# Correlation-weighted context attention, rotary attention layers and a quantised feed-forward stage

A Trainium2 kernel in raw Bass, and a series of changes to it. Each change is traced through the code, then its result is given.

The kernel works on 16 batch items in four groups of `NB` = 4, with one program per engine and semaphores as the only order between them. A first loop over the groups normalises the tokens, transforms them and the context, and fills four columns of `spec` per group; a single stage then turns `spec` into delay weights, which SP stores to DRAM. A second loop over the groups runs the two attention layers and the later feed-forward, with PE filling eight PSUM banks in the fixed order of `psum_order`. `Banks` orders PE against the readers through one `filled` and one `freed` semaphore per bank, and `Signal` and `Chain` order many of this loop's remaining hand-overs, most of the DVE's own read-after-write steps and Pool's. SP loads the next group ahead and stores `x4` at the end of each group.

## The inputs

The reference program's inputs, by name, type and shape:

~~~text
x: float32 [16, 128, 128]
ctx_1024: float32 [16, 77, 128]
L0_xattn_Wq: float32 [128, 128]
L0_xattn_bq: float32 [128]
L0_xattn_Wk: float32 [128, 128]
L0_xattn_bk: float32 [128]
L0_xattn_Wv: float32 [128, 128]
L0_xattn_bv: float32 [128]
L0_xattn_Wo: float32 [128, 128]
L0_xattn_bo: float32 [128]
L0_ffn_wqkv: float32 [2, 128, 1536]
L0_ffn_q_scale: float32 [2, 64]
L0_ffn_k_scale: float32 [2, 64]
L0_ffn_wo: float32 [2, 512, 128]
L0_ffn_ln_g: float32 [2, 128]
L0_ffn_ln_b: float32 [2, 128]
L0_ffn_w1: float32 [2, 128, 682]
L0_ffn_b1: float32 [2, 682]
L0_ffn_w2: float32 [2, 341, 128]
L0_ffn_b2: float32 [2, 128]
L1_xattn_Wq_c: float32 [128, 128]
L1_xattn_bq_c: float32 [128]
L1_xattn_Wk_s: float32 [128, 128]
L1_xattn_bk_s: float32 [128]
L1_xattn_Wv_s: float32 [128, 128]
L1_xattn_bv_s: float32 [128]
L1_xattn_Wq_s: float32 [128, 128]
L1_xattn_bq_s: float32 [128]
L1_xattn_Wk_c: float32 [128, 128]
L1_xattn_bk_c: float32 [128]
L1_xattn_Wv_c: float32 [128, 128]
L1_xattn_bv_c: float32 [128]
L1_xattn_Wg: float32 [128, 256]
L1_xattn_bg: float32 [128]
L1_ffn_w1: float32 [512, 128]
L1_ffn_conv_w: float32 [512, 1, 3]
L1_ffn_conv_b: float32 [512]
L1_ffn_w2: float32 [128, 512]
~~~

## The kernel

This version passes the check below. Parts that the changes do not touch are left out, as marked.

~~~python
from contextlib import ExitStack
import numpy as np
import concourse.bass as bass
from concourse import mybir
F32 = mybir.dt.float32
BF16 = mybir.dt.bfloat16
ALU = mybir.AluOpType
ACT = mybir.ActivationFunctionType
AX = mybir.AxisListType
B, T, D, S = 16, 128, 128, 77
NB = 4
NG = B // NB
LAYERS, HEADS, DH = 2, 8, 64
HALF = HEADS // 2
INNER = HEADS * DH
HID = 341
HT = (128, 128, HID - 256)
DHID = 512
TOPK = int(2 * np.log(T))
MAGIC = 1.5 * 2.0 ** 23
NEG = -1.0e30
LN_EPS = 1e-5
CORR_SCALE = 1.0 / np.sqrt(D)
NBANKS = 8
CONST_COLS = {}
# ... lines 26 to 63 left out
CONST_WIDTH = max(b for _, b in CONST_COLS.values())
WEIGHTS = {"corr_w": 4 * 128, "corr_bv": 1, "lngb": 2 * LAYERS, "b1": LAYERS * 6, "cb": 7,
           "w1": LAYERS * 2 * HID, "q1": DHID, "q2": DHID, "cw": 8 * 128, "wqkv": LAYERS * 3 * INNER,
           "wo": LAYERS * 4 * 128, "w2": LAYERS * 3 * 128}
ROWS = {"bq": 128, "bk": 128, "conv_b": DHID, "bo": 128, "scales": 2 * LAYERS * DH, "conv_w": 3 * DHID}
def places(widths):
    ends = np.cumsum(list(widths.values()))
    return {name: (int(b) - w, int(b)) for (name, w), b in zip(widths.items(), ends)}
WEIGHT_AT, ROW_AT = places(WEIGHTS), places(ROWS)
def weight_array(i):
    a = np.zeros((128, sum(WEIGHTS.values())), np.float32)
    def put(name, at, block):
        at += WEIGHT_AT[name][0]
        a[0:block.shape[0], at:at + block.shape[1]] = block
# ... lines 78 to 103 left out
def row_array(i):
    return np.concatenate([i["L0_xattn_bq"], i["L0_xattn_bk"], i["L1_ffn_conv_b"], i["L0_xattn_bo"],
                           i["L0_ffn_q_scale"].reshape(-1), i["L0_ffn_k_scale"].reshape(-1),
                           i["L1_ffn_conv_w"][:, 0, :].T.reshape(-1)])[None, :]
class Signal:
    def __init__(self, sem, per_group, step=1):
        self.sem, self.per_group, self.step = sem, per_group * step, step
    def raised_by(self, ins):
        ins.then_inc(self.sem, self.step)
        return ins
    def wait(self, eng, g, n):
        eng.wait_ge(self.sem, g * self.per_group + n * self.step)
class Chain(Signal):
    def __init__(self, sem, per_group):
        super().__init__(sem, per_group)
        self.n = 0
    def link(self, eng, g, ins):
        self.n += 1
        self.raised_by(ins)
        self.wait(eng, g, self.n)
def psum_order():
    order = ["vprime", "agg"]
    for l in range(LAYERS):
        order.append(("yT", l))
        def qkv(b):
            return [("q", l, b), ("k", l, b), ("v", l, b)] if b < NB else []
        def turn(b):
            return [("qT", l, b), ("kT", l, b)] if b < NB else []
# ... lines 132 to 149 left out
            order.append(("hqT", b - 1))
    order += [("hqT", NB - 1), "ffn"]
    return order
class Banks:
    def __init__(self, tensors, filled, freed):
        self.tensors, self.filled, self.freed = tensors, filled, freed
        self.at = {name: n for n, name in enumerate(psum_order())}
        self.uses = [len(range(k, len(self.at), NBANKS)) for k in range(NBANKS)]
    def __getitem__(self, name):
        return self.tensors[self.at[name] % NBANKS]
    def wait_free(self, pe, g, name):
        k, n = self.at[name] % NBANKS, self.at[name] // NBANKS
        pe.wait_ge(self.freed[k], g * self.uses[k] + n)
    def fills(self, name, ins):
        ins.then_inc(self.filled[self.at[name] % NBANKS], 1)
    def wait_read(self, eng, g, name):
        k, n = self.at[name] % NBANKS, self.at[name] // NBANKS
        eng.wait_ge(self.freed[k], g * self.uses[k] + n + 1)
    def wait_filled(self, eng, g, name):
        k, n = self.at[name] % NBANKS, self.at[name] // NBANKS
        eng.wait_ge(self.filled[k], g * self.uses[k] + n + 1)
    def frees(self, name, ins):
        ins.then_inc(self.freed[self.at[name] % NBANKS], 1)
def xattn_ffn_stack_kernel(nc, x, ctx_in, ctxT_in, consts, weights, rows_in, out):
    stack = ExitStack()
    with stack:
        def sb(name, shape, dt=F32):
            return stack.enter_context(nc.sbuf_tensor(name, shape, dt))
        def sem(name):
            return stack.enter_context(nc.semaphore(name))
        cst = sb("cst", [128, CONST_WIDTH])
        def const(name, rows=128):
            a, b = CONST_COLS[name]
            return cst[0:rows, a:b]
        ident = const("ident")
        ident_b = sb("ident_b", [128, 128], BF16)
        mask_b = sb("mask_b", [128, HALF, 128], BF16)
        ones = sb("ones", [128, 128])
        first = WEIGHT_AT["q2"][1]
        late = sb("late_weights", [128, sum(WEIGHTS.values()) - first])
        early = sb("early_weights", [128, WEIGHT_AT["cb"][1]])
        def weight(name):
            a, b = WEIGHT_AT[name]
            return early[:, a:b] if b <= WEIGHT_AT["cb"][1] else late[:, a - first:b - first]
# ... lines 194 to 206 left out
        bias_f = sb("bias_f", [128, 2, 128])
        scales = sb("scales", [128, 2, LAYERS, DH])
        rope = sb("rope", [128, LAYERS, 2, 2, DH])
        w1g = sb("w1g", [128, LAYERS, 2 * HID])
        cbs = sb("cbs", [128, 3])
# ... lines 212 to 273 left out
        def within(tensor, at, shape, dt=F32):
            letters = "abcd"[:len(tensor.shape) - 1]
            flat = tensor[:, :] if len(tensor.shape) == 2 else \
                tensor[tuple([slice(None)] * len(tensor.shape))].rearrange(
                    f"p {' '.join(letters)} -> p ({' '.join(letters)})")
            size = int(np.prod(shape[1:]))
            flat = flat[0:shape[0], at:at + size]
            if len(shape) == 2:
                return flat
            letters = "abcd"[:len(shape) - 1]
            return flat.rearrange(f"p ({' '.join(letters)}) -> p {' '.join(letters)}",
                                  **{c: n for c, n in zip(letters, shape[1:])})
# ... lines 286 to 303 left out
        psum = [stack.enter_context(nc.psum_tensor(f"bank{k}", [128, 512], F32)) for k in range(NBANKS)]
        banks = Banks(psum, [sem(f"bank{k}_filled") for k in range(NBANKS)],
                      [sem(f"bank{k}_freed") for k in range(NBANKS)])
        delays = nc.dram_tensor("delay_weights", [B, 2 * 128], F32, kind="Internal").ap()
# ... lines 308 to 322 left out
        f_chain = Chain(sem("search_vector_steps"), 4)
        s_spec = sem("spectra_ready")
        s_corr = sem("correlation_ready")
        s_shift = sem("correlation_shift_ready")
# ... lines 327 to 348 left out
        silq_ready = Signal(sem("quantised_hidden_ready"), NB)
        x4_stored = Signal(sem("x4_stored"), 1, 16)
        steps = Chain(sem("vector_steps"), VECTOR_STEPS)
        pool_steps = Chain(sem("pool_steps"), POOL_STEPS)
# ... lines 353 to 356 left out
        def _(sp):
            def load(dst, src):
                sp.dma_start(dst, src).then_inc(w_loaded, 16)
                weight_loads[0] += 1
            sp.dma_start(cst[:, :], consts).then_inc(c_loaded, 16)
            def packed(name, last=None):
                return weights[:, WEIGHT_AT[name][0]:WEIGHT_AT[last or name][1]]
            def row(name):
                return rows_in[:, ROW_AT[name][0]:ROW_AT[name][1]]
            load(early[:, :], packed("corr_w", "cb"))
            load(corr_rows[:, :, :].rearrange("p a n -> p (a n)"), rows_in[:, 0:256])
            load(scales[:, :, :, :].rearrange("p a l d -> p (a l d)"), row("scales")[0].partition_broadcast(128))
            load(w1.rearrange("p l f -> p (l f)"), packed("w1"))
            load(q1, packed("q1"))
            load(q2, packed("q2"))
            load(conv_w.rearrange("p k c -> p (k c)"), row("conv_w")[0].partition_broadcast(128))
            load(conv_b[:, :], row("conv_b"))
            for b in range(NB):
                load(vprime[S:S + 1, b, :], row("bo"))
            load(late[:, :], packed("cw", "w2"))
            with sp.Fori(0, NG) as g:
                sp.wait_ge(f_spec, g)
                sp.dma_start(x0[:, :, :], x.rearrange("(g b) t d -> g t b d", b=NB)[g]).then_inc(f_loaded, 16)
                sp.dma_start(ctx[:, :, :], ctx_in.rearrange("(g b) t d -> g t b d", b=NB)[g]).then_inc(f_loaded, 16)
            sp.wait_ge(s_delay, 1)
            sp.dma_start(delays, delay_w[:, :, :].rearrange("b a t -> b (a t)")).then_inc(s_stored, 16)
            sp.wait_ge(s_stored, 16)
            def load_tokens(g):
                at_x, at_w = g[0], g[1]
                x_loaded.raised_by(sp.dma_start(
                    x0[:, :, :], bass.AP(x.tensor, at_x, [[D, T], [T * D, NB], [1, D]])))
                hank_loaded.raised_by(sp.dma_start(
                    hank[0:S, :, :], bass.AP(delays.tensor, at_w, [[1, S], [2 * T, NB], [1, T]])))
            def load_context(g):
                ctx_loaded.raised_by(sp.dma_start(
                    ctxT[:, :, :], bass.AP(ctxT_in.tensor, g[2], [[B * S, D], [S, NB], [1, S]])))
            def addresses(g, hold=lambda v: v):
                return hold(g * (NB * T * D)), hold(g * (NB * 2 * T) + T - S), hold(g * (NB * S))
            def turn(g, more):
                hold = sp.snap if more else (lambda v: v)
                here = addresses(g, hold)
                if more:
                    ahead = addresses(g + 1, hold)
                    banks.wait_read(sp, g, "agg")
                    load_tokens(ahead)
                for l in range(LAYERS):
                    for b in range(NB):
                        banks.wait_read(sp, g, ("wo", l, b))
                        shifted[b].raised_by(sp.dma_start(hs[:, b, 0:64], y1[:, b, 0:64]))
                        shifted[b].raised_by(sp.dma_start(hs[1:128, b, 64:128], y1[0:127, b, 64:128]))
                if more:
                    banks.wait_read(sp, g, "qs")
                    load_context(ahead)
                banks.wait_read(sp, g, "ffn")
                x4_stored.raised_by(sp.dma_start(
                    bass.AP(out.tensor, here[0], [[D, T], [T * D, NB], [1, D]]), x4[:, :, :]))
            load_tokens(addresses(0))
            load_context(addresses(0))
            with sp.Fori(0, NG - 1) as g:
                turn(g, True)
            turn(NG - 1, False)
            sp.wait_ge(x4_stored.sem, 16 * NG)
        @block.gpsimd
        def _(pool):
            pool.memset(minus_half[:, :], -0.5)
            pool.memset(ones[:, :], 1.0)
            pool.memset(ones3[:, :], 1.0)
            pool.memset(hank[:, :, :], 1.0)
            pool.memset(vx[:, :, :, :], 1.0)
            pool.memset(hid[:, 2, :], 1.0)
            pool.memset(yT[:, :, :], 0.0)
            pool.memset(hs[:, :, :], 0.0)
            pool.memset(ydT[:, :, :], 0.0).then_inc(pool_set, 1)
            def power(src, dst, raised, target):
                n = src.shape[1]
                return pool.tensor_tensor(dst, src, minus_half[:, 0:n], ALU.pow)
            pool.wait_ge(pool_set, 1)
            with pool.Fori(0, NG) as g:
                pool.wait_ge(f_var, g + 1)
                pool.tensor_tensor(rstd[:, :], vareps[:, :], minus_half[:, 0:NB], ALU.pow).then_inc(f_rstd, 1)
            with pool.Fori(0, NG) as g:
                def ln(n):
                    var_ready.wait(pool, g, n)
                    rstd_ready.raised_by(
                        pool.tensor_tensor(rstd[:, :], vareps[:, :], minus_half[:, 0:NB], ALU.pow))
                ln(1)
                for l in range(LAYERS):
                    for b in range(NB):
                        n, p = l * NB + b + 1, b % 2
                        ssq_ready.wait(pool, g, n)
                        pool_steps.link(pool, g, pool.tensor_tensor(
                            rnorm[:, p, :], ssqc[:, p, :], minus_half[:, :], ALU.pow))
                        banks.wait_read(pool, g, ("k", l, b))
                        pool_steps.link(pool, g, pool.tensor_tensor(
                            t_sum[:, :], t_cos[:, p, :, :].rearrange("p a f -> p (a f)"),
                            t_sin[:, p, :, :].rearrange("p a f -> p (a f)"), ALU.add))
                        if b >= 2:
                            banks.wait_read(pool, g, ("kT", l, b - 2))
                        qk_ready.raised_by(pool.tensor_tensor(
                            qk[:, p, :, :].rearrange("p a (h d) -> p (a h) d", h=HEADS),
                            t_sum[:, :].rearrange("p (h d) -> p h d", d=DH),
                            rnorm[:, p, :].unsqueeze(2).to_broadcast([128, 2 * HEADS, DH]), ALU.mult))
                    ln(2 + l)
                ln(2 + LAYERS)
                banks.wait_read(pool, g, "s2c")
                diff_ready.raised_by(pool.tensor_tensor(mix[:, 0, :, :], c2sT[:, :, :], s2cT[:, :, :],
                                                        ALU.subtract))
                ln(3 + LAYERS)
            assert pool_steps.n == POOL_STEPS, pool_steps.n
        @block.vector
        def _(dve):
            def link0(ins):
                prep_dve.n += 1
                ins.then_inc(prep_dve.sem, 1)
                dve.wait_ge(prep_dve.sem, prep_dve.n)
# ... lines 472 to 474 left out
            dve.tensor_copy(ident_b[:, :], ident)
            dve.tensor_copy(mask_b[:, :, :], const("mask").unsqueeze(1).to_broadcast([128, HALF, 128]))
            dve.tensor_copy(bv_cols[:, :], corr_bv[:, 0:1].to_broadcast([128, S]))
            table = const("rope").rearrange("p (a c d) -> p a c d", a=2, c=2)
# ... lines 479 to 518 left out
                    last = dve.tensor_tensor(b1[0:HT[2], l, part, 2:3], b1[0:HT[2], l, part, 2:3],
                                             psum[7][0:HT[2], at + 2:at + 3], ALU.add)
            link0(last)
            dve.tensor_copy(wvo[:, :], psum[3][:, 0:128])
            link0(dve.tensor_copy(bvo[:, :], psum[3][0:S, 128:256]))
            prep_steps.append(prep_dve.n)
            with dve.Fori(0, NG) as g:
                f_chain.n = 0
                dve.wait_ge(f_loaded, g * 32 + 32)
                for b in range(NB):
                    last = dve.bn_stats(stats[:, b, :], x0[:, b, :])
                f_chain.link(dve, g, last)
                dve.memset(pause[:, :], 0.0)
                for b in range(NB):
                    last = dve.bn_aggr(meanvar[:, b, :], stats[:, b, :])
                f_chain.link(dve, g, last)
                dve.tensor_scalar(vareps[:, :], meanvar[:, :, 1], LN_EPS, None, ALU.add).then_inc(f_var, 1)
                dve.wait_ge(f_rstd, g + 1)
                for b in range(NB):
                    last = dve.tensor_scalar(xn[:, b, :], x0[:, b, :], meanvar[:, b, 0:1], rstd[:, b:b + 1],
                                             ALU.subtract, ALU.mult)
                last.then_inc(f_norm, 1)
                dve.wait_ge(f_proj, g + 1)
                dve.tensor_tensor(spec_q[:, :, :], psum[2][:, :].rearrange("p (b c) -> p b c", b=NB),
                                  bias_f[:, 0, :].unsqueeze(1).to_broadcast([128, NB, 128]), ALU.add)
# ... lines 544 to 548 left out
                dve.tensor_reduce(spec[:, bass.ds(g * NB, NB)], spec_junk[:, :, :], AX.X,
                                  ALU.add).then_inc(s_spec, 1)
            dve.wait_ge(s_corr, 1)
            link0(dve.tensor_copy(corr[:, :], psum[0][0:B, 0:128]))
# ... lines 553 to 559 left out
            dve.wait_ge(s_exp, 1)
            link0(dve.scalar_tensor_tensor(corr_e[:, 1, :], left[:, 1, :], -2.9e38, corr_e[:, 0, :],
                                           ALU.is_le, ALU.mult))
            link0(dve.tensor_reduce(corr_s[:, 1:2], corr_e[:, 1, :], AX.X, ALU.add))
            link0(dve.reciprocal(corr_s[:, 2:3], corr_s[:, 1:2]))
            dve.tensor_scalar(delay_w[:, :, :], corr_e[:, 1, ::-1].unsqueeze(1).to_broadcast([B, 2, 128]),
                              corr_s[:, 2:3], None, ALU.mult).then_inc(s_delay, 1)
            with dve.Fori(0, NG) as g:
                def norm(n, src, dst, raised):
                    for b in range(NB):
                        last = dve.bn_stats(stats[:, b, :], src[:, b, :])
                    steps.link(dve, g, last)
                    dve.memset(pause[:, :], 0.0)
                    for b in range(NB):
                        last = dve.bn_aggr(meanvar[:, b, :], stats[:, b, :])
                    steps.link(dve, g, last)
                    var_ready.raised_by(
                        dve.tensor_scalar(vareps[:, :], meanvar[:, :, 1], LN_EPS, None, ALU.add))
                    rstd_ready.wait(dve, g, n)
                    for b in range(NB):
                        last = dve.tensor_scalar(dst[:, b, :], src[:, b, :], meanvar[:, b, 0:1],
                                                 rstd[:, b:b + 1], ALU.subtract, ALU.mult)
                    raised.raised_by(last)
                banks.wait_filled(dve, g, "vprime")
                u = banks["vprime"]
# ... lines 585 to 587 left out
                banks.wait_filled(dve, g, "agg")
                x_loaded.wait(dve, g, 1)
                ins = dve.tensor_tensor(x1[:, :, :].rearrange("p b d -> p (b d)"), banks["agg"][:, :],
                                        x0[:, :, :].rearrange("p b d -> p (b d)"), ALU.add)
# ... lines 592 to 594 left out
                for l in range(LAYERS):
                    def rotary(b):
                        if b >= NB:
                            return
                        n, p = l * NB + b, b % 2
                        sq_ready.wait(dve, g, 2 * n + 2)
                        steps.link(dve, g, dve.tensor_reduce(
                            ssq[:, p, :], sq[:, p, :, :].rearrange("p a (h d) -> p (a h) d", h=HEADS),
                            AX.X, ALU.add))
                        ssq_ready.raised_by(dve.tensor_scalar(ssqc[:, p, :], ssq[:, p, :], 1e-24, None, ALU.max))
                        if b >= 2:
                            qk_ready.wait(dve, g, n - 1)
                        for part, name in enumerate(("q", "k")):
                            u = banks[(name, l, b)]
                            cos = rope[:, l, part, 0, :].unsqueeze(1).to_broadcast([128, HEADS, DH])
                            sin = rope[:, l, part, 1, :].rearrange("p (c d) -> p c d", c=2)\
                                .unsqueeze(1).to_broadcast([128, HEADS, 2, DH // 2])
                            dve.tensor_tensor(t_cos[:, p, part, :].rearrange("p (h d) -> p h d", d=DH),
                                              u[:, :].rearrange("p (h d) -> p h d", d=DH), cos, ALU.mult)
                            ins = dve.tensor_tensor(
                                t_sin[:, p, part, :].rearrange("p (h c d) -> p h c d", c=2, d=DH // 2),
                                u[:, :].rearrange("p (h c d) -> p h c d", c=2, d=DH // 2)[:, :, ::-1, :],
                                sin, ALU.mult)
                            banks.frees((name, l, b), ins)
                    def attended(b):
                        banks.wait_filled(dve, g, ("wo", l, b))
                        ins = dve.tensor_tensor(y1[:, b, :], banks[("wo", l, b)][:, 0:128], y0[:, b, :], ALU.add)
                        banks.frees(("wo", l, b), ins)
                    rotary(0)
                    rotary(1)
                    for b in range(NB):
                        n, p = l * NB + b, b % 2
                        for s in range(2):
                            banks.wait_filled(dve, g, ("sim", l, b, s))
                            nmax_ready.raised_by(dve.tensor_reduce(
                                nmax[:, p, HALF * s:HALF * s + HALF],
                                banks[("sim", l, b, s)][:, :].rearrange("p (h j) -> p h j", h=HALF),
                                AX.X, ALU.max, negate=True))
                        rotary(b + 2)
                        for s in range(2):
                            banks.wait_filled(dve, g, ("o", l, b, s))
                            u = banks[("o", l, b, s)][:, 0:HALF * (DH + 1)].rearrange("p (h d) -> p h d", h=HALF)
                            steps.link(dve, g, dve.reciprocal(rsum[:, p, HALF * s:HALF * s + HALF], u[:, :, DH]))
                            ins = dve.tensor_tensor(
                                o[:, p, s::2, :], u[:, :, 0:DH],
                                rsum[:, p, HALF * s:HALF * s + HALF].unsqueeze(2).to_broadcast([128, HALF, DH]),
                                ALU.mult)
                            banks.frees(("o", l, b, s), ins)
                            if s == 0 and b:
                                attended(b - 1)
                    attended(NB - 1)
                    for b in range(NB):
                        shifted[b].wait(dve, g, 2 * l + 2)
                    norm(2 + l, hs, xn, hn_ready)
                    for j in range(3):
                        rows = HT[j]
                        banks.wait_filled(dve, g, ("up", l, j))
# ... lines 652 to 661 left out
                x2_ready.raised_by(dve.tensor_tensor(x2[:, :, :], x1[:, :, :], y0[:, :, :], ALU.add))
                x2_ready.wait(dve, g, 1)
                norm(2 + LAYERS, x2, xn, z_ready)
                for n, (name, rows, keys) in enumerate((("s1", 128, S), ("s2", S, 128))):
# ... lines 666 to 670 left out
                for n, (p, rows, keys) in enumerate(((p1, 128, S), (p2, S, 128))):
# ... lines 672 to 677 left out
                    if n == 0:
                        cprob_ready.wait(dve, g, 1)
                banks.wait_read(dve, g, "g")
                diff_ready.wait(dve, g, 1)
                steps.link(dve, g, dve.scalar_tensor_tensor(mix[:, 1, :, :], gt[:, :, :], 1.0, mix[:, 0, :, :],
                                                            ALU.add, ALU.mult))
# ... lines 684 to 691 left out
                steps.n += 1
                steps.wait(dve, g, steps.n)
                def token_scales(am):
                    steps.link(dve, g, dve.tensor_scalar(am[:, 0, :], am[:, 0, :], 1e-5, None, ALU.max))
                    steps.link(dve, g, dve.reciprocal(am[:, 2, :], am[:, 0, :]))
                    dve.tensor_scalar(am[:, 1, :], am[:, 2, :], 127.0, None, ALU.mult)
# ... lines 698 to 710 left out
                    p = b % 2
                    am = amax2[:, :, b:b + 1]
                    banks.wait_read(dve, g, ("h", b))
                    steps.link(dve, g, dve.tensor_reduce(am[:, 0, :], sil[:, p, :], AX.X, ALU.max,
                                                         apply_absolute_value=True))
                    token_scales(am)
                    steps.link(dve, g, dve.tensor_scalar(am[:, 3, :], am[:, 0, :], qscale[:, 4:5], None, ALU.mult))
                    steps.link(dve, g, dve.tensor_scalar(silq[:, p, :], sil[:, p, :], am[:, 1, :], MAGIC,
                                                         ALU.mult, ALU.add))
                    silq_ready.raised_by(dve.tensor_scalar(silb[:, p, :], silq[:, p, :], MAGIC, 127.0,
                                                           ALU.subtract, ALU.min))
                banks.wait_filled(dve, g, "ffn")
                x4_stored.wait(dve, g, 0)
                for b in range(NB):
                    last = dve.scalar_tensor_tensor(x4[:, b, :], banks["ffn"][:, b * 128:b * 128 + 128],
                                                    amax2[:, 3, b:b + 1], x3[:, b, :], ALU.mult, ALU.add)
                banks.frees("ffn", last)
            assert steps.n == VECTOR_STEPS, steps.n
        @block.scalar
        def _(act):
            act.wait_ge(prep_dve.sem, 5)
            for n in range(3):
                act.dma_start(conv_b3[n:n + 1, :], conv_parts[:, n, :]).then_inc(conv_loaded, 16)
            with act.Fori(0, NG) as g:
                act.wait_ge(f_spec, g + 1)
                act.activation(spec_t[:, 0, :, :].rearrange("p b f -> p (b f)"), psum[0][:, :], ACT.Copy)
                act.activation(spec_t[:, 1, :, :].rearrange("p b f -> p (b f)"), psum[1][:, :],
                               ACT.Copy).then_inc(f_copied, 1)
            act.wait_ge(s_shift, 1)
            act.activation(corr_e[:, 0, :], corr[:, :], ACT.Exp, bias=corr_s[:, 0:1]).then_inc(s_exp, 1)
            with act.Fori(0, NG) as g:
                def copy(name, dst, rows=128, cols=512):
                    banks.wait_filled(act, g, name)
                    ins = act.activation(dst, banks[name][0:rows, 0:cols], ACT.Copy)
                    banks.frees(name, ins)
                for l in range(LAYERS):
                    banks.wait_filled(act, g, ("yT", l))
# ... lines 748 to 752 left out
                    def squares(b):
# ... lines 754 to 756 left out
                        if b >= 2:
                            ssq_ready.wait(act, g, n - 1)
                        for part, name in enumerate(("q", "k")):
                            banks.wait_filled(act, g, (name, l, b))
                            sq_ready.raised_by(act.activation(sq[:, p, part, :], banks[(name, l, b)][:, :],
                                                              ACT.Square))
                        banks.wait_filled(act, g, ("v", l, b))
                        ins = act.activation(vx[:, b, :, 0:DH],
                                             banks[("v", l, b)][:, :].rearrange("p (h d) -> p h d", h=HEADS),
                                             ACT.Copy)
                        banks.frees(("v", l, b), ins)
                    def turned(b):
                        if b >= NB:
                            return
                        copy(("qT", l, b), qT[:, b % 2, :, :].rearrange("p a t -> p (a t)"))
                        copy(("kT", l, b), kT[:, b % 2, :, :].rearrange("p a t -> p (a t)"))
                    def out_turned(b):
                        copy(("oT", l, b), oT[:, b % 2, :, :].rearrange("p a t -> p (a t)"))
# ... lines 775 to 777 left out
                    for b in range(NB):
                        n, p = l * NB + b, b % 2
                        for s in range(2):
                            nmax_ready.wait(act, g, 2 * n + s + 1)
                            for h in range(HALF):
                                ins = act.activation(prob[:, p, s, h, :],
                                                     banks[("sim", l, b, s)][:, h * 128:h * 128 + 128], ACT.Exp,
                                                     bias=nmax[:, p, HALF * s + h:HALF * s + h + 1])
                            banks.frees(("sim", l, b, s), ins)
                        squares(b + 2)
# ... lines 788 to 801 left out
                def shifted_copy(name, dst, bias, cols=512, scale=1.0):
                    banks.wait_filled(act, g, name)
                    ins = act.activation(dst.rearrange("p b t -> p (b t)"), banks[name][:, 0:cols], ACT.Identity,
                                         bias=bias, scale=scale)
                    banks.frees(name, ins)
# ... lines 807 to 812 left out
                for n, (name, p, rows, keys) in enumerate((("s1", p1, 128, S), ("s2", p2, S, 128))):
                    cmax_ready.wait(act, g, n + 1)
                    for b in range(NB):
                        ins = act.activation(p[:, b, :], banks[name][0:rows, b * keys:(b + 1) * keys], ACT.Exp,
# ... lines 817 to 830 left out
                def hidden_turned(b):
                    banks.wait_filled(act, g, ("hqT", b))
                    ins = act.activation(silT[:, b, :, :].rearrange("p a t -> p (a t)"),
                                         banks[("hqT", b)][:, :].bitcast(BF16)[:, 0:512], ACT.Copy)
                    banks.frees(("hqT", b), ins)
                for b in range(NB):
                    banks.wait_filled(act, g, ("h", b))
                    if b >= 2:
                        silq_ready.wait(act, g, b - 1)
                    ins = act.activation(sil[:, b % 2, :], banks[("h", b)][:, :], ACT.Silu)
                    banks.frees(("h", b), ins)
# ... lines 842 to 845 left out
        def _(pe):
# ... lines 847 to 862 left out
            pe.matmul(psum[3][0:S, 128:256], bv_cols[:, :], corr_w[:, 3, :], start=True,
                      stop=True).then_inc(prep_pe, 1)
            pe.wait_ge(prep_dve.sem, prep_steps[0])
            dft = const("dft")
            with pe.Fori(0, NG) as g:
                pe.wait_ge(f_norm, g + 1)
                for b in range(NB):
                    pe.matmul(psum[0][:, b * 128:b * 128 + 128], xn[:, b, :], dft, start=True, stop=True)
                    ins = pe.matmul(psum[1][:, b * 128:b * 128 + 128], ctx[:, b, :], dft[0:S, :], start=True,
                                    stop=True)
                ins.then_inc(f_spec, 1)
                pe.wait_ge(f_copied, g + 1)
                pe.wait_ge(s_spec, g)
                for b in range(NB):
                    pe.matmul(psum[2][:, b * 128:b * 128 + 128], spec_t[:, 0, b, :], corr_w[:, 0, :], start=True,
                              stop=True)
                    ins = pe.matmul(psum[3][:, b * 128:b * 128 + 128], spec_t[:, 1, b, :], corr_w[:, 1, :],
                                    start=True, stop=True)
                ins.then_inc(f_proj, 1)
            pe.wait_ge(s_spec, NG)
            pe.matmul(psum[0][0:B, 0:128], spec[:, :], const("inverse_dft"), start=True,
                      stop=True).then_inc(s_corr, 1)
            pe.wait_ge(s_delay, 1)
            pe.wait_ge(conv_loaded, 48)
            with pe.Fori(0, NG) as g:
                def turn(name, parts, rows=128, width=128, idn=None, dt=None):
                    banks.wait_free(pe, g, name)
                    u = banks[name] if dt is None else banks[name][:, :].bitcast(dt)
                    for n, part in enumerate(parts):
                        ins = pe.transpose(u[0:rows, n * width:(n + 1) * width], part,
                                           (ident if idn is None else idn)[0:width, 0:width])
                    banks.fills(name, ins)
                def whole(name, pairs, rows=128, cols=512):
                    banks.wait_free(pe, g, name)
                    for n, (lhsT, rhs) in enumerate(pairs):
                        ins = pe.matmul(banks[name][0:rows, 0:cols], lhsT, rhs, start=(n == 0),
                                        stop=(n == len(pairs) - 1))
                    banks.fills(name, ins)
                def each(name, products, rows=128, width=128):
                    banks.wait_free(pe, g, name)
                    for m, pairs in enumerate(products):
                        for n, (lhsT, rhs) in enumerate(pairs):
                            ins = pe.matmul(banks[name][0:rows, m * width:(m + 1) * width], lhsT, rhs,
                                            start=(n == 0), stop=(n == len(pairs) - 1))
                    banks.fills(name, ins)
                ctx_loaded.wait(pe, g, 1)
                each("vprime", [[(ctxT[:, b, :], wvo[:, :])] for b in range(NB)], rows=S)
                banks.wait_read(pe, g, "vprime")
                hank_loaded.wait(pe, g, 1)
                each("agg", [[(hank[:, b, :], vprime[:, b, :])] for b in range(NB)])
                for l in range(LAYERS):
                    if l:
                        banks.wait_read(pe, g, ("down", l - 1))
                    else:
                        y_ready.wait(pe, g, 1)
                    turn(("yT", l), [y0[:, b, :] for b in range(NB)])
                    def qkv(b):
                        if b >= NB:
                            return
                        for n, name in enumerate(("q", "k", "v")):
                            whole((name, l, b), [(yT[:, b, :], wqkv[:, l, n * INNER:(n + 1) * INNER])])
                    def turns(b):
                        if b >= NB:
                            return
                        qk_ready.wait(pe, g, l * NB + b + 1)
                        for n, name in enumerate(("qT", "kT")):
                            turn((name, l, b), [qk[:, b % 2, n, a * 128:a * 128 + 128] for a in range(4)])
                    def scores(b):
                        names = [("sim", l, b, s) for s in range(2)]
                        for name in names:
                            banks.wait_free(pe, g, name)
                            pe.matmul(banks[name][:, :], ident_b[:, :],
                                      mask_b[:, :, :].rearrange("p h j -> p (h j)"),
                                      start=True, stop=False, skip_group_check=True)
                        for h in range(HALF):
                            for s, name in enumerate(names):
                                ins = pe.matmul(banks[name][:, h * 128:h * 128 + 128],
# ... lines 940 to 944 left out
                    def weighted(b, s):
                        banks.wait_read(pe, g, ("pT", l, b, s))
                        each(("o", l, b, s), [[(probT[:, s, h, :], vx[:, b, 2 * h + s, :])]
                                              for h in range(HALF)], width=DH + 1)
                    def out_turns(b):
                        banks.wait_read(pe, g, ("o", l, b, 1))
                        turn(("oT", l, b), [o[:, b % 2, 2 * a:2 * a + 2, :].rearrange("p h d -> p (h d)")
                                            for a in range(4)])
                    def project(b):
                        banks.wait_read(pe, g, ("oT", l, b))
                        whole(("wo", l, b), [(oT[:, b % 2, a, :], wo[:, l, a, :]) for a in range(4)], cols=128)
# ... lines 956 to 976 left out
                    project(NB - 1)
                    hn_ready.wait(pe, g, l + 1)
                    turn(("hT", l), [xn[:, b, :] for b in range(NB)])
                    banks.wait_read(pe, g, ("hT", l))
# ... lines 981 to 988 left out
                    each(("down", l), [[(hid[:, 0, b * 128:b * 128 + 128], w2[:, l, 0, :]),
                                        (hid[:, 1, b * 128:b * 128 + 128], w2[:, l, 1, :]),
                                        (hid[0:k3, 2, b * 128:b * 128 + 128], w2[0:k3, l, 2, :])]
                                       for b in range(NB)])
                z_ready.wait(pe, g, 1)
                turn("zT", [xn[:, b, :] for b in range(NB)])
                banks.wait_read(pe, g, "zT")
# ... lines 996 to 1008 left out
                each("s2", [[(qsT[:, b, :], kcT[:, b, :])] for b in range(NB)], rows=S)
                cprob_ready.wait(pe, g, 1)
                turn("p1T", [p1[:, b, :] for b in range(NB)], rows=S)
                for name in ("p1T", "vs"):
                    banks.wait_read(pe, g, name)
                each("c2s", [[(vs[:, b, :], p1T[:, b, :])] for b in range(NB)])
                cprob_ready.wait(pe, g, 2)
                each("a", [[(p2[:, b, :], const("interp", S))] for b in range(NB)])
                for name in ("a", "vc"):
# ... lines 1018 to 1021 left out
                whole("g", [(cw[:, 6, :], c2sT[:, :, :].rearrange("p b t -> p (b t)")),
                            (cw[:, 7, :], s2cT[:, :, :].rearrange("p b t -> p (b t)"))])
                mix_ready.wait(pe, g, 1)
                turn("mixT", [gt[:, b, :] for b in range(NB)])
                yd_ready.wait(pe, g, 1)
                turn("dT", [yd[:, b, :] for b in range(NB)])
                def hidden_turns(b):
                    silq_ready.wait(pe, g, b + 1)
                    turn(("hqT", b), [silb[:, b % 2, a * 128:a * 128 + 128] for a in range(4)],
                         idn=ident_b, dt=BF16)
# ... lines 1032 to 1041 left out
VECTOR_STEPS = 65
POOL_STEPS = 2 * NB * LAYERS
_INS = ['x', 'ctx', 'ctxT', 'constants', 'weights', 'rows']
_OUTS = [((B, T, D), 'float32')]
def kernel(**inputs):
# ... lines 1047 to 1055 left out
    for name in _INS:
        a = _np.ascontiguousarray(laid[name])
        arrays[f"in_{name}_dram"] = a
        args.append(nc.dram_tensor(f"in_{name}_dram", a.shape, _mybir.dt.from_np(a.dtype), kind="ExternalInput").ap())
    for i, (shape, dtype) in enumerate(_OUTS):
        dt = _mybir.dt.from_np(_np.dtype(dtype))
        args.append(nc.dram_tensor(f"out_{i}_dram", shape, dt, kind="ExternalOutput").ap())
# ... lines 1063 to 1066 left out
~~~

## The check

Each version is built for the chip and then run in the instruction-level simulator with its race detector on. The run must end, and the outputs must be finite and agree with the reference within bounds. A version can fail by a data race (a PSUM bank conflict among them), a semaphore race, a deadlock, NaN or inf, wrong values, a read of memory that it has not written, or a refusal by the build. The simulator fills memory that was never written with NaN and refuses most reads of bytes that still belong to an earlier tile.

## Change 1, to the kernel above

This one passes the check and is taken as given; a later change starts from it.

~~~diff
--- before.py
+++ after.py
@@ -159,12 +159,12 @@
         return self.tensors[self.at[name] % NBANKS]
     def wait_free(self, pe, g, name):
         k, n = self.at[name] % NBANKS, self.at[name] // NBANKS
-        pe.wait_ge(self.freed[k], g * self.uses[k] + n)
+        pe.wait_ge(self.freed[k], g * self.uses[k] + n + 1)
     def fills(self, name, ins):
         ins.then_inc(self.filled[self.at[name] % NBANKS], 1)
     def wait_read(self, eng, g, name):
         k, n = self.at[name] % NBANKS, self.at[name] // NBANKS
-        eng.wait_ge(self.freed[k], g * self.uses[k] + n + 1)
+        eng.wait_ge(self.freed[k], g * self.uses[k] + n + 2)
     def wait_filled(self, eng, g, name):
         k, n = self.at[name] % NBANKS, self.at[name] // NBANKS
         eng.wait_ge(self.filled[k], g * self.uses[k] + n + 1)
@@ -375,7 +375,7 @@
                 load(vprime[S:S + 1, b, :], row("bo"))
             load(late[:, :], packed("cw", "w2"))
             with sp.Fori(0, NG) as g:
-                sp.wait_ge(f_spec, g)
+                sp.wait_ge(f_spec, g + 1)
                 sp.dma_start(x0[:, :, :], x.rearrange("(g b) t d -> g t b d", b=NB)[g]).then_inc(f_loaded, 16)
                 sp.dma_start(ctx[:, :, :], ctx_in.rearrange("(g b) t d -> g t b d", b=NB)[g]).then_inc(f_loaded, 16)
             sp.wait_ge(s_delay, 1)
@@ -415,9 +415,14 @@
             with sp.Fori(0, NG - 1) as g:
                 turn(g, True)
             turn(NG - 1, False)
-            sp.wait_ge(x4_stored.sem, 16 * NG)
+            sp.wait_ge(x4_stored.sem, 16 * (NG + 1))
         @block.gpsimd
         def _(pool):
+            for k in range(NBANKS):
+                pool.sem_inc(banks.freed[k], 1)
+            pool.sem_inc(f_spec, 1)
+            pool.sem_inc(s_spec, 1)
+            pool.sem_inc(x4_stored.sem, 16)
             pool.memset(minus_half[:, :], -0.5)
             pool.memset(ones[:, :], 1.0)
             pool.memset(ones3[:, :], 1.0)
@@ -720,7 +725,7 @@
                     silq_ready.raised_by(dve.tensor_scalar(silb[:, p, :], silq[:, p, :], MAGIC, 127.0,
                                                            ALU.subtract, ALU.min))
                 banks.wait_filled(dve, g, "ffn")
-                x4_stored.wait(dve, g, 0)
+                x4_stored.wait(dve, g, 1)
                 for b in range(NB):
                     last = dve.scalar_tensor_tensor(x4[:, b, :], banks["ffn"][:, b * 128:b * 128 + 128],
                                                     amax2[:, 3, b:b + 1], x3[:, b, :], ALU.mult, ALU.add)
@@ -732,7 +737,7 @@
             for n in range(3):
                 act.dma_start(conv_b3[n:n + 1, :], conv_parts[:, n, :]).then_inc(conv_loaded, 16)
             with act.Fori(0, NG) as g:
-                act.wait_ge(f_spec, g + 1)
+                act.wait_ge(f_spec, g + 2)
                 act.activation(spec_t[:, 0, :, :].rearrange("p b f -> p (b f)"), psum[0][:, :], ACT.Copy)
                 act.activation(spec_t[:, 1, :, :].rearrange("p b f -> p (b f)"), psum[1][:, :],
                                ACT.Copy).then_inc(f_copied, 1)
@@ -872,14 +877,14 @@
                                     stop=True)
                 ins.then_inc(f_spec, 1)
                 pe.wait_ge(f_copied, g + 1)
-                pe.wait_ge(s_spec, g)
+                pe.wait_ge(s_spec, g + 1)
                 for b in range(NB):
                     pe.matmul(psum[2][:, b * 128:b * 128 + 128], spec_t[:, 0, b, :], corr_w[:, 0, :], start=True,
                               stop=True)
                     ins = pe.matmul(psum[3][:, b * 128:b * 128 + 128], spec_t[:, 1, b, :], corr_w[:, 1, :],
                                     start=True, stop=True)
                 ins.then_inc(f_proj, 1)
-            pe.wait_ge(s_spec, NG)
+            pe.wait_ge(s_spec, NG + 1)
             pe.matmul(psum[0][0:B, 0:128], spec[:, :], const("inverse_dft"), start=True,
                       stop=True).then_inc(s_corr, 1)
             pe.wait_ge(s_delay, 1)
~~~

## Change 2, to the kernel above

~~~diff
--- before.py
+++ after.py
@@ -528,7 +528,6 @@
                 for b in range(NB):
                     last = dve.bn_stats(stats[:, b, :], x0[:, b, :])
                 f_chain.link(dve, g, last)
-                dve.memset(pause[:, :], 0.0)
                 for b in range(NB):
                     last = dve.bn_aggr(meanvar[:, b, :], stats[:, b, :])
                 f_chain.link(dve, g, last)
~~~

In the first DVE loop, the `memset` of `pause` between the `bn_stats` and `bn_aggr` instructions is removed. Two things are to be checked: whether the `f_chain` wait alone guarantees that all four `bn_stats` writes to `stats` have landed before `bn_aggr` reads them, and whether the links counted per group still equal the 4 given to `f_chain`.

`f_chain.link(dve, g, last)` attaches an increment to the fourth `bn_stats` and makes the DVE wait for `g * 4 + 1`. The Trainium skill's page "PSUM — Partial Sum Buffer" states that an increment attached to an engine instruction fires on its completion, so `stats[:, 3, :]` has landed when the wait passes. The other three `bn_stats` raise nothing. The page "VectorE: DVE Perf Modes" says that a semaphore or one intervening DVE instruction removes the stale read between a DVE writer and a DVE reader. Blocks 0, 1 and 2 each have at least one later `bn_stats` before `bn_aggr`, and the semaphore wait besides. No printed line reads `pause`, so its `memset` carried no data.

The removed `memset` was passed to no `link` and had no `then_inc`. `f_chain.n` restarts at 0 in each group, becomes 1 at the `bn_stats` and 2 at the `bn_aggr`, and the diff neither adds nor drops a link. The semaphore still rises by the 4 that `Chain` multiplies by `g`, so every later wait keeps its target.

Verdict: it passes the check.

Result: the version passed the check.

## Change 3, to the kernel above

~~~diff
--- before.py
+++ after.py
@@ -569,7 +569,6 @@
                     for b in range(NB):
                         last = dve.bn_stats(stats[:, b, :], src[:, b, :])
                     steps.link(dve, g, last)
-                    dve.memset(pause[:, :], 0.0)
                     for b in range(NB):
                         last = dve.bn_aggr(meanvar[:, b, :], stats[:, b, :])
                     steps.link(dve, g, last)
~~~

In `norm`, the DVE's `memset` of `pause` between the `bn_stats` and `bn_aggr` instructions is removed. Two things are to be checked: whether the links counted by `steps` in each group still equal `VECTOR_STEPS`, and whether the `steps` wait alone guarantees that all four `bn_stats` writes to `stats` have landed before `bn_aggr` reads them.

`steps.n` grows by 1 in each `steps.link`, and `norm` calls `link` twice: once with the last `bn_stats` and once with the last `bn_aggr`. The removed `memset` was handed to neither and carried no increment. The count checked by `assert steps.n == VECTOR_STEPS` therefore stays 65, and so does the factor of `g` in each wait.

Four `bn_stats` write `stats[:, 0, :]` to `stats[:, 3, :]`, and four `bn_aggr` read them. The increment sits on the fourth `bn_stats`, and the DVE waits for it before the first `bn_aggr`. By the Trainium skill's page "PSUM — Partial Sum Buffer", such an increment fires when its instruction completes, which covers block 3. By its page "VectorE: DVE Perf Modes", one intervening DVE instruction also clears a same-engine read-after-write. Block 0 has three `bn_stats` after it, block 1 two and block 2 one, all ahead of the wait. `pause` is read by no printed line, so the `memset` supplied no operand, and `bn_aggr` reads landed statistics.

Verdict: it passes the check.

Result: the version passed the check.

## Change 4, on top of change 1

~~~diff
--- before.py
+++ after.py
@@ -877,14 +877,14 @@
                                     stop=True)
                 ins.then_inc(f_spec, 1)
                 pe.wait_ge(f_copied, g + 1)
-                pe.wait_ge(s_spec, g + 1)
+                pe.wait_ge(s_spec, g)
                 for b in range(NB):
                     pe.matmul(psum[2][:, b * 128:b * 128 + 128], spec_t[:, 0, b, :], corr_w[:, 0, :], start=True,
                               stop=True)
                     ins = pe.matmul(psum[3][:, b * 128:b * 128 + 128], spec_t[:, 1, b, :], corr_w[:, 1, :],
                                     start=True, stop=True)
                 ins.then_inc(f_proj, 1)
-            pe.wait_ge(s_spec, NG + 1)
+            pe.wait_ge(s_spec, NG)
             pe.matmul(psum[0][0:B, 0:128], spec[:, :], const("inverse_dft"), start=True,
                       stop=True).then_inc(s_corr, 1)
             pe.wait_ge(s_delay, 1)
~~~

The PE's two waits on `s_spec` return to `g` and `NG`, while Pool's initial increment of `s_spec` stays. Two things are to be checked: whether the DVE's reads of `psum[2]` and `psum[3]` for one group are ordered before the PE's matmuls for the next, and whether every column of `spec` is written before the `inverse_dft` matmul reads it.

PE's projections into `psum[2]` and `psum[3]` for group g stand after `pe.wait_ge(f_norm, g + 1)`. The DVE raises `f_norm` in its own group g, after all of group g - 1, whose last instruction is the `tensor_reduce` into `spec`. The Trainium skill's page "PSUM — Partial Sum Buffer" makes the DVE's queue strict FIFO, and the `f_chain` waits of group g lie between. The reads for g - 1 are thus over before PE writes again, even though `s_spec` at `g` now includes Pool's step.

Each DVE group fills 4 of the 16 columns of `spec` and adds 1 to `s_spec`. Pool's 1 and the three steps of groups 0 to 2 make 4, which is `NG`. When PE has issued the projections of group 3, its wait on `s_spec` is already satisfied. The DVE starts on these projections only after `f_proj` reaches 4, and must add and reduce before columns 12 to 15 exist. PE's next matmul, with `const("inverse_dft")`, takes `spec[:, :]` whole and reads those four columns unwritten.

Verdict: it reads memory that it has not written, or goes out of bounds.

Result: the version read memory that it had not written, or went out of bounds.

~~~text
RuntimeError: Attempt to read data for sbuf tensor spec (id: 30) accessed memory that's partially uninitialized
~~~
